# A change to a kernel

A Trainium2 kernel in raw Bass. Each change is traced through the code before it is run; then its result is given, and at the end why.

## The inputs

From the reference program:

~~~python
kernel_name = 'mk_seq_postln_d2_jaxref_r8_95e276'
~~~

The reference program's inputs, by name, type and shape:

~~~text
L0_attn_x: float32 [4, 512, 128]
L0_attn_ln_g: float32 [128]
L0_attn_ln_b: float32 [128]
L0_attn_W_h: float32 [128, 512]
L0_attn_b_h: float32 [512]
L0_attn_W_qk: float32 [128, 128]
L0_attn_b_qk: float32 [128]
L0_attn_os_gamma: float32 [4, 128]
L0_attn_os_beta: float32 [4, 128]
L0_attn_rel_emb: float32 [32, 1]
L0_attn_W_out: float32 [256, 128]
L0_attn_b_out: float32 [128]
L0_ffn_Wg: float32 [128, 8]
L0_ffn_We: float32 [8, 128, 128]
L1_attn_w_qkv: float32 [384, 128]
L1_attn_wq_map: float32 [8, 8]
L1_attn_bq_map: float32 [8]
L1_attn_wk_map: float32 [8, 8]
L1_attn_bk_map: float32 [8]
L1_attn_w_out: float32 [128, 128]
L1_ffn_bn_gamma: float32 [128]
L1_ffn_bn_beta: float32 [128]
L1_ffn_w_q: float32 [2048, 128]
L1_ffn_keys_p: float32 [8, 32, 2, 128]
L1_ffn_down: float32 [8192, 128]
L1_ffn_up: float32 [8192, 128]
~~~

## The kernel

This version passes the check below. Parts that the changes do not touch are left out, as marked.

~~~python
from contextlib import ExitStack
import numpy as np
import concourse.bass as bass
from concourse import mybir
ALU = mybir.AluOpType
ACT = mybir.ActivationFunctionType
X = mybir.AxisListType.X
F32 = mybir.dt.float32
BF16 = mybir.dt.bfloat16
F16 = mybir.dt.float16
U32 = mybir.dt.uint32
P = 128
EPS = 1e-5
MASKED = -1e30
FEAT_SCALE, SCORE_SCALE = 2.0 ** 12, 2.0 ** 14
WEIGHT_SCALE = 4096.0
class Sem:
    def __init__(self, handle, per=1, start=0):
        self.h, self.per, self.start, self.seen = handle, per, start, 0
    def at(self, b, k):
        return b * self.per + (k + self.start)
def wait(eng, s, b, k=None):
    eng.wait_ge(s.h, s.at(b, s.per if k is None else k))
def wait_last(eng, s, b):
    assert s.start
    eng.wait_ge(s.h, s.at(b, 0))
class Shared:
    pass
def bucket_of(rel, buckets=32, max_dist=128):
    nb = buckets // 2
    n, exact = abs(rel), nb // 2
    if n < exact:
        return n + (nb if rel < 0 else 0)
    large = np.log(np.float32(n) / np.float32(exact)) / np.float32(np.log(max_dist / exact)) * np.float32(nb - exact)
    return min(exact + int(large), nb - 1) + (nb if rel < 0 else 0)
def bucket_runs(group):
    row = [bucket_of(m - (group - 1)) for m in range(2 * group - 1)]
    runs, i = [], 0
    while i < len(row):
        j = i + 1
        step = row[j] - row[i] if j < len(row) and row[j] - row[i] in (0, 1) else 0
        while j < len(row) and row[j] - row[j - 1] == step:
            j += 1
        runs.append((i, j - i, row[i], step))
        i = j
    return runs
def build(nc, x, ln_g, ln_b, W_h, b_h, W_qk, b_qk, os_gamma, os_beta, rel_emb, W_out, b_out, Wg, We,
          w_qkv, wq_map, bq_map, wk_map, bk_map, w_out, bn_gamma, bn_beta, w_q, keys_p, down, up, out):
    B, N, D = x.shape
    HID = W_h.shape[1] // 2
    EC = HID // P
    GROUP = 32
    T = N // P
    E = Wg.shape[1]
    HEADS, HD = D // wq_map.shape[0], wq_map.shape[0]
    QUADS = HEADS // 4
    NH, NK, _, KD = keys_p.shape
    K = 8
    SETS = 2 * NH
    EH = NK * NK // P
    PAIRS = T // 2
    ctx = ExitStack()
    with ctx:
        def sb(name, shape, dt=F32):
            return ctx.enter_context(nc.sbuf_tensor(name, shape, dt))
        def sem(name, per=1):
            s = Sem(ctx.enter_context(nc.semaphore(name)), per)
            return s
        psum = ctx.enter_context(nc.psum_tensor("psum", [P, 8, 512], F32))
        bank = [psum[:, i, :] for i in range(8)]
        ident = sb("ident", [P, P])
# ... lines 72 to 102 left out
        rel_row = nc.dram_tensor("rel_row", [2 * GROUP], F32, kind="Internal").ap()
# ... lines 104 to 109 left out
        def load(eng, group, dst, src):
            load_count[group] = load_count.get(group, 0) + 1
            eng.dma_start(dst, src, allow_slow_non_contiguous=True).then_inc(loaded[group].h, 16)
        def arrived(eng, group):
            eng.wait_ge(loaded[group].h, 16 * load_count[group])
        def col(v):
            return v.rearrange("(p a) -> p a", a=1)
        def rows(v, n=P):
            return bass.AP(v.tensor, v.offset, [[0, n]] + [list(s) for s in v.ap])
        def bc(ap, shape):
            return ap.broadcast_to(shape)
        setup_sb = ExitStack()
        wqn = setup_sb.enter_context(nc.sbuf_tensor("wqn", [P, SETS, P], F32))
        keysn = setup_sb.enter_context(nc.sbuf_tensor("keysn", [P, 2, 2, KD], F32))
        keys_t = setup_sb.enter_context(nc.sbuf_tensor("keys_t", [P, 2, 2, P], F32))
        downn = setup_sb.enter_context(nc.sbuf_tensor("downn", [P, EH, P], F32))
        iota_u = setup_sb.enter_context(nc.sbuf_tensor("iota_u", [P, P], F32))
        with nc.Block() as block:
# ... lines 128 to 165 left out
            @block.gpsimd
            def _(pool):
                nc.gpsimd.memset(ident[:], 0.0)
                nc.gpsimd.memset(minus_half[:], -0.5)
# ... lines 170 to 174 left out
                nc.gpsimd.iota(iota_u[:], pattern=[[1, P]], base=0, channel_multiplier=0,
                               allow_small_or_imprecise_dtypes=True).then_inc(consts.h, 1)
                pool.wait_ge(consts.h, 1)
                nc.gpsimd.affine_select(ident[:], ident[:], pattern=[[-1, P]], compare_op=ALU.not_equal, fill=1.0,
                                        base=0, channel_multiplier=1)
# ... lines 180 to 191 left out
                nc.gpsimd.affine_select(same_quad[:], same_quad[:], pattern=[[-32, 4]], compare_op=ALU.is_ge,
                                        fill=0.0, base=0, channel_multiplier=1).then_inc(consts.h, 1)
                pool.wait_ge(consts.h, 2)
                nc.gpsimd.affine_select(same8[:], same8[:], pattern=[[HD, HEADS], [0, HD]], compare_op=ALU.is_ge,
                                        fill=0.0, base=HD - 1, channel_multiplier=-1)
# ... lines 197 to 199 left out
            def _(dve):
# ... lines 201 to 211 left out
                for i in range(2):
                    nc.vector.tensor_tensor(maps_bd[:, i], same8[:],
                                            bc(bank[0][:, HD * i:HD * i + HD].unsqueeze(1), [P, HEADS, HD]),
                                            ALU.mult).then_inc(dset.h, 1)
                dve.wait_ge(setup_mm.h, 2)
                nc.vector.tensor_copy(wcomb[:], bank[2][:, 0:3 * P])
# ... lines 218 to 231 left out
            def _(pe):
# ... lines 233 to 242 left out
                nc.tensor.transpose(bank[2][:, 2 * P:3 * P], wqkv[:, 2, :], ident[:])
                nc.tensor.transpose(bank[2][:, 3 * P:4 * P], wout1[:], ident[:]).then_inc(setup_mm.h, 1)
                arrived(pe, "keys")
                for a in range(2):
# ... lines 247 to 265 left out
        shared.B, shared.D, shared.E, shared.EC, shared.EH, shared.GROUP = B, D, E, EC, EH, GROUP
        shared.HD, shared.HEADS, shared.HID, shared.K, shared.N, shared.NH = HD, HEADS, HID, K, N, NH
        shared.NK, shared.PAIRS, shared.QUADS, shared.SETS, shared.T, shared.arrived = NK, PAIRS, QUADS, SETS, T, arrived
        shared.b_col, shared.bank, shared.bc, shared.bet, shared.bh_gate, shared.bh_v = b_col, bank, bc, bet, bh_gate, bh_v
        shared.bias_t, shared.bn_b, shared.bn_g, shared.bn_mv, shared.bn_raw, shared.bn_scale = bias_t, bn_b, bn_g, bn_mv, bn_raw, bn_scale
        shared.bout, shared.bqk_col, shared.causal, shared.down_t, shared.dset, shared.g_col = bout, bqk_col, causal, down_t, dset, g_col
        shared.gam, shared.ident, shared.iota_e, shared.iota_hi, shared.iota_k, shared.iota_lo = gam, ident, iota_e, iota_hi, iota_k, iota_lo
# ... lines 273 to 278 left out
def wait_apart(eng, spare, s, value):
    eng.wait_ge(s.h, value)
    eng.sem_inc(spare, 1)
def layer_norm(nc, dve, spare, b, own, stats, mv, rstd, src, dst, tiles, var_ok, rstd_ok, done, ready=None):
    half = tiles // 2
    for i in range(2):
# ... lines 285 to 290 left out
        for u in range(half * i, half * i + half):
            wait_apart(dve, spare, own, own.at(b, own.seen - half + u - half * i + 1))
            ins = nc.vector.bn_aggr(mv[:, u, :], stats[:, u, :])
        ins.then_inc(own.h, 1)
# ... lines 295 to 303 left out
def layers_loop(nc, v):
    B, N, D, T, E, EC, HID = v.B, v.N, v.D, v.T, v.E, v.EC, v.HID
    HEADS, HD, QUADS, GROUP = v.HEADS, v.HD, v.QUADS, v.GROUP
    bank, psum, ident, bc, arrived = v.bank, v.psum, v.ident, v.bc, v.arrived
    Y_BANK = (2, 6, 0, 4)
    VW = HD + 1
    ctx = ExitStack()
    with ctx:
        def sb(name, shape, dt=F32):
            return ctx.enter_context(nc.sbuf_tensor(name, shape, dt))
        primed = []
        def sem(name, per=1, start=0):
            s = Sem(ctx.enter_context(nc.semaphore(name)), per, start)
            if start:
                primed.append(s)
            return s
# ... lines 320 to 397 left out
        with nc.Block() as block:
            @block.gpsimd
            def _(pool):
                for s in primed:
                    pool.sem_inc(s.h, 1)
                nc.gpsimd.memset(vparts[:], 0.0).then_inc(pads.h, 1)
                pool.wait_ge(pads.h, 1)
                nc.gpsimd.memset(vparts[:, :, :, 0, HD:VW], 1.0).then_inc(pads.h, 1)
                arrived(pool, "l0")
                def inverse_root(b, k):
                    for i in range(2):
                        q = slice(T // 2 * i, T // 2 * (i + 1))
                        wait(pool, var_ok, b, 2 * k - 1 + i)
                        nc.gpsimd.tensor_tensor(rstd[:, q], rstd[:, q], bc(v.minus_half[:].unsqueeze(1), [P, T // 2, 1]),
                                                ALU.pow).then_inc(rstd_ok.h, 1)
                with pool.Fori(0, B) as b:
                    inverse_root(b, 1)
                    wait_last(pool, x1_ok, b)
                    wait_apart(pool, spare, v.x_in, v.x_in.at(b, 16))
                    xs = v.xall[:, bass.ds(b * T, T), :]
                    nc.gpsimd.tensor_tensor(xres[:], xs, xs, ALU.add).then_inc(xres_ok.h, 1)
                    wait(pool, xres_ok, b, 1)
                    nc.gpsimd.tensor_tensor(xres[:], xres[:], bc(v.bout[:].unsqueeze(1), [P, T, P]), ALU.add)\
                        .then_inc(xres_ok.h, 1)
                    wait_last(pool, out_mm, b)
                    wait_apart(pool, spare, qk_ok, qk_ok.at(b, 1))
                    for h in (1, 3):
                        nc.gpsimd.tensor_scalar(heads_t[:, h, :], qk_t[:], v.gam[:, h:h + 1], v.bet[:, h:h + 1],
                                                ALU.mult, ALU.add).then_inc(lin_ok.h, 1)
                    for k in (2, 3):
                        inverse_root(b, k)
                    for i in range(2):
                        rows = slice(2 * HEADS * 2 * i, 2 * HEADS * 2 * (i + 1))
                        wait(pool, min_ok, b, i + 1)
                        nc.gpsimd.tensor_tensor(pe_in[:, rows, 1, :], bc(pmin[:, rows].unsqueeze(2), [P, 4 * HEADS, HD]),
                                                pm[:, 2 * i:2 * i + 2].rearrange("p t h d -> p (t h) d"),
                                                ALU.subtract).then_inc(neg_ok.h, 1)
                    wait(pool, v1_ok, b)
                    nc.gpsimd.tensor_tensor(vrest[:].rearrange("p t (h d) -> p t h d", d=HD), values[:],
                                            vparts[:, :, :, 0, 0:HD], ALU.subtract).then_inc(vrest_ok.h, 1)
                    wait(pool, v2_ok, b)
                    nc.gpsimd.tensor_tensor(vparts[:, :, :, 2, 0:HD], vrest[:].rearrange("p t (h d) -> p t h d", d=HD),
                                            vparts[:, :, :, 1, 0:HD], ALU.subtract).then_inc(v3_ok.h, 1)
                    for u in range(T):
                        for g in range(1, 4):
                            wait(pool, shi_ok, b, 4 * u + g + 1)
                            nc.gpsimd.tensor_tensor(s_lo[:, u % 2, g, :], masked[u % 2][:, g, :], s_hi[:, u % 2, g, :],
                                                    ALU.subtract).then_inc(slo_ok.h, 1)
                        if u == 0:
                            wait(pool, st1_ok, b)
                            nc.gpsimd.tensor_tensor(state_flat, state_flat, part[0], ALU.subtract)\
                                .then_inc(st_rest.h, 1)
                            wait(pool, st2_ok, b)
                            nc.gpsimd.tensor_tensor(part[2], state_flat, part[1], ALU.subtract).then_inc(st3_ok.h, 1)
                    inverse_root(b, 4)
                    wait_apart(pool, spare, x3_ok, x3_ok.at(b, T))
                    nc.gpsimd.tensor_copy(v.x3[:, bass.ds(b * T, T), :], x3b[:]).then_inc(x3_kept.h, 1)
            @block.scalar
            def _(act):
                nc.scalar.copy(ident16[:], ident[:]).then_inc(ident16_ok.h, 1)
                act.wait_ge(pads.h, 2)
                arrived(act, "l0")
                with act.Fori(0, B) as b:
# ... lines 461 to 476 left out
                    wait(act, link_mm, b)
                    nc.scalar.copy(link[:].rearrange("p t d -> p (t d)"), bank[7][:]).then_inc(link_ok.h, 1)
                    wait(act, kv_mm, b)
                    nc.scalar.mul(kv[:], bank[0][:, 0:HID], 1.0 / N).then_inc(kv_ok.h, 1)
                    wait(act, x1t_mm, b)
                    nc.scalar.copy(x1t[:], bank[4][:]).then_inc(x1t_ok.h, 1)
                    wait(act, shift_ok, b)
                    nc.scalar.activation(gate[:], gate[:], ACT.Exp).then_inc(exp_ok.h, 1)
                    wait(act, x2t_mm, b)
                    nc.scalar.copy(x2t[:], bank[4][:]).then_inc(x2t_ok.h, 1)
                    for i in range(2):
                        wait(act, pm_ok, b, i + 1)
# ... lines 489 to 491 left out
                    wait(act, v_ok, b)
                    nc.scalar.copy(vparts[:, :, :, 0, 0:HD], values[:]).then_inc(v1_ok.h, 1)
                    for i in range(2):
                        rows = slice(4 * HEADS * i, 4 * HEADS * (i + 1))
# ... lines 496 to 498 left out
                    for i in range(2):
# ... lines 500 to 509 left out
                        for u in (2 * i, 2 * i + 1):
                            wait(act, ft_mm, b, u + 1)
                            q = 4 + 2 * (u % 2)
                            nc.scalar.mul(q_hi[:, u].rearrange("p c t -> p (c t)"), bank[q], FEAT_SCALE)\
                                .then_inc(qhi_ok.h, 1)
                            nc.scalar.copy(k_t[:, u].rearrange("p c t -> p (c t)"), bank[q + 1]).then_inc(ft_ok.h, 1)
                    for u in range(T):
                        for g in range(4):
                            wait(act, masked_ok, b, 4 * u + g + 1)
                            if u >= 2 and g == 0:
                                wait(act, num_mm, b, u - 1)
                            nc.scalar.copy(s_hi[:, u % 2, g, :], masked[u % 2][:, g, :]).then_inc(shi_ok.h, 1)
                        if u == 0:
                            wait(act, st_ok, b)
                            nc.scalar.copy(part[0], state_flat).then_inc(st1_ok.h, 1)
                            wait(act, st_rest, b)
                            nc.scalar.copy(part[1], state_flat).then_inc(st2_ok.h, 1)
                    wait(act, yt_mm, b)
                    nc.scalar.copy(yt[:], bank[2]).then_inc(yt_ok.h, 1)
                    wait(act, x3t_mm, b)
                    nc.scalar.copy(v.x3t[:, bass.ds(b * N, N)], bank[4][:]).then_inc(x3t_ok.h, 1)
            @block.vector
            def _(dve):
                def step(ins, plain=False):
                    ins.then_inc(own.h, 1)
                    own.seen += 1
                    if plain:
                        wait_apart(dve, spare, own, own.at(bb, own.seen))
                    else:
                        dve.wait_ge(own.h, own.at(bb, own.seen))
                def norm(src, dst, done):
                    layer_norm(nc, dve, spare, bb, own, stats, mv, rstd, src, dst, T, var_ok, rstd_ok, done)
# ... lines 542 to 544 left out
                with dve.Fori(0, B) as b:
# ... lines 546 to 557 left out
                    for h in (0, 2):
                        nc.vector.tensor_scalar(heads_t[:, h, :], qk_t[:], v.gam[:, h:h + 1], v.bet[:, h:h + 1],
                                                ALU.mult, ALU.add).then_inc(quad_ok.h, 1)
                    wait(dve, sim_mm, b)
                    step(nc.vector.scalar_tensor_tensor(sim[:], bank[6][:].rearrange("p (t i) -> p t i", t=T),
# ... lines 563 to 629 left out
                    for i in range(2):
                        rows = slice(4 * HEADS * i, 4 * HEADS * (i + 1))
                        half = pm[:, 2 * i:2 * i + 2].rearrange("p t h d -> p (t h) d")
                        wait(dve, pm_ok, b, i + 1)
                        nc.vector.tensor_reduce(pmin[:, rows], half, X, ALU.min).then_inc(min_ok.h, 1)
                        step(nc.vector.tensor_reduce(pmax[:, rows], half, X, ALU.max))
                        nc.vector.tensor_tensor(pe_in[:, rows, 0, :], half,
                                                bc(pmax[:, rows].unsqueeze(2), [P, 4 * HEADS, HD]),
                                                ALU.subtract).then_inc(pos_ok.h, 1)
                    def low_q(u):
                        wait(dve, qhi_ok, b, u + 1)
                        nc.vector.scalar_tensor_tensor(
                            q_lo[:, u].rearrange("p c t -> p (c t)"), bank[4 + 2 * (u % 2)], FEAT_SCALE,
                            q_hi[:, u].rearrange("p c t -> p (c t)"), ALU.mult, ALU.subtract).then_inc(qlo_ok.h, 1)
                    for i in range(2):
                        rows = slice(4 * HEADS * i, 4 * HEADS * (i + 1))
# ... lines 646 to 655 left out
                        for u in (2 * i, 2 * i + 1):
                            nc.vector.scalar_tensor_tensor(
                                k16[:, u, :, 2 * HD:4 * HD], feat[:, u, 1, :, 0:2 * HD], FEAT_SCALE,
                                k16[:, u, :, 0:2 * HD], ALU.mult, ALU.subtract).then_inc(k16_ok.h, 1)
                    for u in range(2, T):
                        low_q(u)
# ... lines 662 to 678 left out
                    def summed(u):
                        wait(dve, num_mm, b, u + 1)
                        nc.vector.tensor_reduce(
                            sums[:, u], bank[u][:, 0:HEADS * 3 * VW].rearrange("p (h a f) -> p h f a", a=3, f=VW),
                            X, ALU.add).then_inc(sums_ok.h, 1)
                    for u in range(T):
                        for g in range(4):
# ... lines 686 to 690 left out
                            nc.vector.tensor_tensor(
                                masked[u % 2][:, g, :].rearrange("p (c t) -> p c t", c=QUADS),
                                bank[4 + g].rearrange("p (c t) -> p c t", c=QUADS),
                                bc(v.causal[:].unsqueeze(1), [P, QUADS, P]), ALU.mult).then_inc(masked_ok.h, 1)
                        wait(dve, shi_ok, b, 4 * u + 1)
                        nc.vector.tensor_tensor(s_lo[:, u % 2, 0, :], masked[u % 2][:, 0, :], s_hi[:, u % 2, 0, :],
# ... lines 697 to 719 left out
            def _(pe):
# ... lines 721 to 724 left out
                with pe.Fori(0, B) as b:
# ... lines 726 to 798 left out
                    for u in range(T):
# ... lines 800 to 805 left out
                        for c in range(QUADS):
                            nc.tensor.transpose(bank[q][:, P * c:P * c + P],
                                                feat[:, u, 0, 4 * c:4 * c + 4, :].rearrange("p h f -> p (h f)"),
                                                ident[:])
                        wait(pe, k16_ok, b, u + 1)
                        for c in range(QUADS):
# ... lines 812 to 815 left out
                    def products():
                        wait(pe, v3_ok, b)
                        for u in range(T - 1):
                            for c in range(QUADS):
                                at = 4 * 3 * VW * c
                                ins = nc.tensor.matmul(bank[u + 1][:, at:at + 4 * 3 * VW],
                                                       k16[:, u, 4 * c:4 * c + 4, :].rearrange("p h f -> p (h f)"),
                                                       vparts[:, u, 4 * c:4 * c + 4].rearrange("p h a f -> p (h a f)"),
                                                       start=True, stop=True)
                        ins.then_inc(st_mm.h, 1)
                    def scores(u):
# ... lines 827 to 829 left out
                        for g in range(4):
                            if u:
                                wait(pe, masked_ok, b, 4 * (u - 1) + g + 1)
                            r = slice(32 * g, 32 * g + 32)
                            for c in range(QUADS):
                                for q in (q_hi, q_lo):
# ... lines 836 to 838 left out
                    def numerators(u):
# ... lines 840 to 852 left out
                        for g in range(4):
                            for c in range(QUADS):
                                h, q = 4 * c + g, slice(P * c, P * c + P)
                                at = 3 * VW * h
                                nc.tensor.matmul(bank[u][:, at:at + 2 * VW], s_lo[:, u % 2, g, q],
# ... lines 858 to 871 left out
                    for u in range(T):
                        ins = nc.tensor.transpose(bank[2][:, P * u:P * u + P], y[:, u, :], ident[:])
                    ins.then_inc(yt_mm.h, 1)
                    wait(pe, yt_ok, b)
# ... lines 876 to 879 left out
                    for u in range(T):
                        wait(pe, x3_ok, b, u + 1)
                        ins = nc.tensor.transpose(
                            bank[4][:, P * u:P * u + P], x3b[:, u, :], ident[:])
                    ins.then_inc(x3t_mm.h, 1)
OWN_LAYERS = 77
def peer(nc, v):
    B, N, T, NH, NK, K, SETS, EH = v.B, v.N, v.T, v.NH, v.NK, v.K, v.SETS, v.EH
    bank, ident, bc, arrived = v.bank, v.ident, v.bc, v.arrived
    HK = NH * K
    LB = 512 // (2 * EH)
    QB = P // LB
    TILES = B * T
    PAIRS = TILES // 2
    PB = T // 2
    IN_LO = P // NK
    ctx = ExitStack()
    with ctx:
        def sb(name, shape, dt=F32):
            return ctx.enter_context(nc.sbuf_tensor(name, shape, dt))
        def sem(name, per=1):
            return Sem(ctx.enter_context(nc.semaphore(name)), per)
        bn_inv, bn_shift = sb("bn_inv", [P, 1]), sb("bn_shift", [P, 1])
        iota_r = sb("iota_r", [P, K, HK], F16)
        iota_hi4 = sb("iota_hi4", [P, EH, 2], F16)
        ident_h = sb("ident_h", [P, P], F16)
        xn = sb("xn", [P, N])
        keysims = sb("keysims", [P, 4, SETS, NK])
        side, side_i = sb("side", [P, 4, SETS, K]), sb("side_i", [P, 4, SETS, K], U32)
        side_f = sb("side_f", [P, 4, 2, K, NH], F16)
        cand = sb("cand", [P, 2, NH, K, K])
        best, best_i = sb("best", [P, 2, HK]), sb("best_i", [P, 2, HK], U32)
        rc, rc16 = sb("rc", [P, 2, 2, HK], U32), sb("rc16", [P, 2, 2, HK], F16)
        eq = sb("eq", [P, 2, K, 2, HK], F16)
        weight = sb("weight", [P, 2, HK])
        sides_t = sb("sides_t", [P, 2, P], U32)
        w_t, w_hi, w_lo = sb("w_t", [P, P]), sb("w_hi", [P, P], F16), sb("w_lo", [P, P], F16)
        in_lo, lo_t, hi_t = sb("in_lo", [P, P], U32), sb("lo_t", [P, P], F16), sb("hi_t", [P, P], F16)
        hot_lo = sb("hot_lo", [P, P // 2, P, 2], F16)
        hot_hi = sb("hot_hi", [P, P // 2, EH, 2], F16)
        hot_w = sb("hot_w", [P, 2, P // 2, 2, EH, 2], F16)
        hid = sb("hid", [P, 2, T, EH, P])
        mix = sb("mix", [P, 2 * EH, P])
        z4, o4 = sb("z4", [P, 2, 2, P]), sb("o4", [P, 2, 2, P])
        stats, mv, rstd = sb("stats4", [P, 2, 6]), sb("mv4", [P, 2, 2, 2]), sb("rstd4", [P, 2, 2, 1])
        bn_var, bn_pow, bn_own, bn_done = sem("bn_var"), sem("bn_pow"), sem("bn_own"), sem("bn_done")
        tables, ident_ok, zeroed = sem("tables4"), sem("ident_h_ok"), sem("zeroed")
        xn_ok, ksim_mm, ksim_ok = sem("xn_ok"), sem("ksim_mm"), sem("ksim_ok")
        h_mm, h_ok = sem("h_mm", EH), sem("h_ok", EH)
        side_ok, found_ok, side_f_ok = sem("side_ok"), sem("found_ok"), sem("side_f_ok")
        cand_ok, best_ok, rc_ok, rc16_ok = sem("cand_ok"), sem("best_ok"), sem("rc_ok"), sem("rc16_ok")
        eq_is, eq_ok, sig_ok = sem("eq_is"), sem("eq_ok"), sem("sig_ok")
        dec_mm, dec_ok, split_ok = sem("dec_mm"), sem("dec_ok"), sem("split_ok")
        hot_ok, g_mm, mix_ok = sem("hot_ok", QB), sem("g_mm", QB), sem("mix_ok", QB)
        out_mm, z4_ok, var_ok, rstd_ok = sem("out4_mm"), sem("z4_ok"), sem("var4_ok"), sem("rstd4_ok")
        o4_ok, stored = sem("o4_ok"), (sem("stored0", 16), sem("stored1", 16))
        own = sem("dve_own4", 0)
        with nc.Block() as block:
            @block.sync
            def _(sp):
                for p in range(PAIRS):
                    wait(sp, o4_ok, p)
                    sp.dma_start(v.out[p // PB, 2 * P * (p % PB):2 * P * (p % PB + 1), :]
                                 .rearrange("(t p) d -> p t d", p=P), o4[:, p % 2]).then_inc(stored[p % 2].h, 16)
                for s in stored:
                    sp.wait_ge(s.h, 16 * PAIRS // 2)
            @block.gpsimd
            def _(pool):
                def candidates(u):
                    wait(pool, side_ok, u)
                    if u >= 2:
                        wait(pool, best_ok, u - 2)
                    nc.gpsimd.tensor_tensor(
                        cand[:, u % 2], bc(side[:, u % 4, 0:NH, :].unsqueeze(3), [P, NH, K, K]),
                        bc(side[:, u % 4, NH:SETS, :].unsqueeze(2), [P, NH, K, K]), ALU.add).then_inc(cand_ok.h, 1)
                def numbers(u):
                    wait(pool, side_f_ok, u)
                    wait(pool, eq_is, u)
                    hit = eq[:, :, :, u % 2].rearrange("p i r (h k) -> p (i r) h k", k=K)
                    nc.gpsimd.tensor_tensor(
                        hit, hit, bc(side_f[:, u % 4].rearrange("p i r h -> p (i r) h").unsqueeze(3), [P, 2 * K, NH, K]),
                        ALU.mult)\
                        .then_inc(eq_ok.h, 1)
                def root(p):
                    wait(pool, var_ok, p)
                    nc.gpsimd.tensor_tensor(rstd[:, p % 2], rstd[:, p % 2],
                                            bc(v.minus_half[:].unsqueeze(1), [P, 2, 1]), ALU.pow).then_inc(rstd_ok.h, 1)
                pool.wait_ge(bn_var.h, 1)
                nc.gpsimd.tensor_tensor(bn_inv[:], bn_inv[:], v.minus_half[:], ALU.pow).then_inc(bn_pow.h, 1)
                nc.gpsimd.memset(hot_w[:], 0.0).then_inc(zeroed.h, 1)
                for u in (0, 1):
                    candidates(u)
                for p in range(-1, PAIRS):
                    if p + 1 < PAIRS:
                        for u in (2 * p + 2, 2 * p + 3):
                            numbers(u)
                    if p + 2 < PAIRS:
                        for u in (2 * p + 4, 2 * p + 5):
                            candidates(u)
                    if p >= 0:
                        root(p)
            @block.scalar
            def _(act):
                def normed(b):
                    if b:
                        wait(act, ksim_mm, T * b - 1)
                    nc.scalar.activation(xn[:], v.x3t[:, N * b:N * b + N], ACT.Identity, bias=bn_shift[:],
                                         scale=v.bn_scale[:]).then_inc(xn_ok.h, 1)
                def key_scores(u):
                    wait(act, ksim_mm, u)
                    if u >= 4:
                        wait(act, found_ok, u - 4)
                    nc.scalar.copy(keysims[:, u % 4].rearrange("p s k -> p (s k)"), bank[6][:]).then_inc(ksim_ok.h, 1)
                def hidden(b, c):
                    if b >= 2:
                        wait(act, mix_ok, PB * (b - 1) - 1)
                    wait(act, h_mm, b, c + 1)
                    nc.scalar.activation(hid[:, b % 2, :, c, :], bank[7][:].rearrange("p (t l) -> p t l", t=T),
                                         ACT.Gelu).then_inc(h_ok.h, 1)
                def side_numbers(u):
                    wait(act, found_ok, u)
                    if u >= 4:
                        wait(act, eq_ok, u - 4)
                    nc.scalar.copy(side_f[:, u % 4].rearrange("p i r h -> p i h r"),
                                   side_i[:, u % 4].rearrange("p (i h) r -> p i h r", i=2)).then_inc(side_f_ok.h, 1)
                def rows_columns(u):
                    wait(act, rc_ok, u)
                    if u >= 2:
                        wait(act, eq_is, u - 2)
                    nc.scalar.copy(rc16[:, u % 2], rc[:, u % 2]).then_inc(rc16_ok.h, 1)
                def sigmoids(u):
                    wait(act, best_ok, u)
                    if u >= 2:
                        wait(act, dec_mm, u // 2 - 1)
                    nc.scalar.activation(weight[:, u % 2], best[:, u % 2], ACT.Sigmoid).then_inc(sig_ok.h, 1)
                def decoded(p):
                    wait(act, dec_mm, p)
                    if p:
                        wait(act, split_ok, p - 1)
                        wait(act, g_mm, p - 1)
                    nc.scalar.copy(sides_t[:].rearrange("p i l -> p (i l)"), bank[1][:, 0:2 * P])
                    nc.scalar.mul(w_hi[:], bank[1][:, 2 * P:3 * P], WEIGHT_SCALE)
                    nc.scalar.copy(w_t[:], bank[1][:, 2 * P:3 * P]).then_inc(dec_ok.h, 1)
                nc.scalar.copy(ident_h[:], ident[:]).then_inc(ident_ok.h, 1)
                for c in (0, 1):
                    hidden(0, c)
                act.wait_ge(bn_done.h, 1)
                normed(0)
                for u in (0, 1):
                    key_scores(u)
                for u in (0, 1):
                    side_numbers(u)
                for p in range(-1, PAIRS):
                    if p >= 0:
                        decoded(p)
                    if p >= 0 and p + 2 < PAIRS and (p + 2) % PB == 0:
                        normed((p + 2) // PB)
                    for u in (2 * p + 2, 2 * p + 3):
                        if u < TILES:
                            rows_columns(u)
                        if u + 2 < TILES:
                            key_scores(u + 2)
                    if p + 1 < PAIRS:
                        for u in (2 * p + 2, 2 * p + 3):
                            sigmoids(u)
                    if p < 0:
                        for c in range(2, EH):
                            hidden(0, c)
                    elif p // PB + 1 < B:
                        for c in range(EH // PB * (p % PB), EH // PB * (p % PB + 1)):
                            hidden(p // PB + 1, c)
                    if p + 2 < PAIRS:
# ... lines 1052 to 1054 left out
            def _(dve):
                def step(ins):
                    ins.then_inc(own.h, 1)
                    own.seen += 1
                    dve.wait_ge(own.h, own.seen)
                def first_choice(u):
                    wait(dve, ksim_ok, u)
                    for s in range(SETS):
                        ins = nc.vector.max(side[:, u % 4, s, :], keysims[:, u % 4, s, :])
                    ins.then_inc(side_ok.h, 1)
                    wait(dve, side_ok, u)
                    for s in range(SETS):
                        ins = nc.vector.max_index(side_i[:, u % 4, s, :], side[:, u % 4, s, :], keysims[:, u % 4, s, :])
                    ins.then_inc(found_ok.h, 1)
                def second_choice(u):
                    wait(dve, cand_ok, u)
                    for h in range(NH):
                        ins = nc.vector.max(best[:, u % 2, K * h:K * h + K],
                                            cand[:, u % 2, h].rearrange("p r c -> p (r c)"))
                    step(ins)
                    for h in range(NH):
                        ins = nc.vector.max_index(best_i[:, u % 2, K * h:K * h + K], best[:, u % 2, K * h:K * h + K],
                                                  cand[:, u % 2, h].rearrange("p r c -> p (r c)"))
                    ins.then_inc(best_ok.h, 1)
                    wait(dve, best_ok, u)
                    nc.vector.tensor_scalar(rc[:, u % 2, 0, :], best_i[:, u % 2], 3, None, ALU.logical_shift_right)
                    nc.vector.tensor_scalar(rc[:, u % 2, 1, :], best_i[:, u % 2], K - 1, None, ALU.bitwise_and)\
                        .then_inc(rc_ok.h, 1)
                def which_side(u):
                    wait(dve, rc16_ok, u)
                    nc.vector.tensor_tensor(
                        eq[:, :, :, u % 2], bc(rc16[:, u % 2].unsqueeze(2), [P, 2, K, HK]),
                        bc(iota_r[:].unsqueeze(1), [P, 2, K, HK]), ALU.is_equal).then_inc(eq_is.h, 1)
                def one_hots(p):
                    wait(dve, dec_ok, p)
                    if p:
                        wait(dve, g_mm, p - 1)
                    nc.vector.tensor_scalar(in_lo[:], sides_t[:, 0], IN_LO - 1, None, ALU.bitwise_and)
                    step(nc.vector.scalar_tensor_tensor(w_lo[:], w_t[:], WEIGHT_SCALE, w_hi[:], ALU.mult, ALU.subtract))
                    nc.vector.tensor_tensor(hi_t[:], sides_t[:, 0], in_lo[:], ALU.subtract)
                    step(nc.vector.scalar_tensor_tensor(lo_t[:], in_lo[:], float(NK), sides_t[:, 1], ALU.mult, ALU.add))
                    step(nc.vector.tensor_tensor(
                        hot_hi[:], bc(hi_t[:].rearrange("p (j s) -> p j s", s=2).unsqueeze(2), [P, P // 2, EH, 2]),
                        bc(iota_hi4[:].unsqueeze(1), [P, P // 2, EH, 2]), ALU.is_equal))
                    for t in range(2):
                        q = slice(HK * t, HK * t + HK)
                        for i, w in enumerate((w_hi, w_lo)):
                            ins = nc.vector.tensor_tensor(
                                hot_w[q, i, :, t], hot_hi[q],
                                bc(w[q].rearrange("p (j s) -> p j s", s=2).unsqueeze(2), [HK, P // 2, EH, 2]),
                                ALU.mult)
                    ins.then_inc(split_ok.h, 1)
                    if p:
                        normal(p - 1)
                    for q in range(QB):
                        lanes, pairs = slice(LB * q, LB * q + LB), slice(LB // 2 * q, LB // 2 * (q + 1))
                        nc.vector.tensor_tensor(
                            hot_lo[:, pairs],
                            bc(lo_t[:, lanes].rearrange("p (j s) -> p j s", s=2).unsqueeze(2), [P, LB // 2, P, 2]),
                            bc(v.iota_lo[:].unsqueeze(1), [P, LB // 2, P, 2]), ALU.is_equal).then_inc(hot_ok.h, 1)
                def weigh(p):
                    b, at = p // PB, 2 * (p % PB)
                    for q in range(QB):
                        wait(dve, g_mm, p, q + 1)
                        if q == 0:
                            wait(dve, h_ok, b)
                        if q == 0 and p:
                            wait(dve, out_mm, p - 1)
                        lanes = slice(LB * q, LB * q + LB)
                        nc.vector.scalar_tensor_tensor(
                            mix[:, :, lanes], bank[2 + q][:].rearrange("p (l e) -> p e l", e=2 * EH), 1.0 / WEIGHT_SCALE,
                            hid[:, b % 2, at:at + 2, :, lanes].rearrange("p t e l -> p (t e) l"),
                            ALU.mult, ALU.mult).then_inc(mix_ok.h, 1)
                def residual(p):
                    wait(dve, out_mm, p)
                    nc.vector.tensor_tensor(z4[:, p % 2], bank[0][:, 0:2 * P].rearrange("p (t d) -> p t d", t=2),
                                            v.x3[:, 2 * p:2 * p + 2, :], ALU.add).then_inc(z4_ok.h, 1)
                    wait(dve, z4_ok, p)
                    for t in range(2):
                        ins = nc.vector.bn_stats(stats[:, t, :], z4[:, p % 2, t])
                    step(ins)
                    for t in range(2):
                        ins = nc.vector.bn_aggr(mv[:, p % 2, t], stats[:, t, :])
                    step(ins)
                    nc.vector.tensor_scalar(rstd[:, p % 2], mv[:, p % 2, :, 1:2], EPS, None, ALU.add).then_inc(var_ok.h, 1)
                def normal(p):
                    wait(dve, rstd_ok, p)
                    if p >= 2:
                        wait(dve, stored[p % 2], p // 2 - 1)
                    for t in range(2):
                        ins = nc.vector.tensor_scalar(o4[:, p % 2, t], z4[:, p % 2, t], mv[:, p % 2, t, 0:1],
                                                      rstd[:, p % 2, t], ALU.subtract, ALU.mult)
                    ins.then_inc(o4_ok.h, 1)
                arrived(dve, "bn")
                nc.vector.bn_aggr(v.bn_mv[:], v.bn_raw[:].rearrange("p b s -> p (b s)")).then_inc(bn_own.h, 1)
                dve.wait_ge(bn_own.h, 1)
                nc.vector.tensor_scalar(bn_inv[:], v.bn_mv[:, 1:2], EPS, None, ALU.add).then_inc(bn_var.h, 1)
                nc.vector.tensor_copy(iota_r[:], bc(v.iota_k[:].unsqueeze(2), [P, K, HK]))
                nc.vector.tensor_scalar(iota_hi4[:], v.iota_hi[:], float(IN_LO), None, ALU.mult).then_inc(tables.h, 1)
                dve.wait_ge(bn_pow.h, 1)
                nc.vector.tensor_tensor(v.bn_scale[:], bn_inv[:], v.bn_g[:], ALU.mult).then_inc(bn_own.h, 1)
                dve.wait_ge(bn_own.h, 2)
                nc.vector.tensor_tensor(bn_shift[:], v.bn_mv[:, 0:1], v.bn_scale[:], ALU.mult).then_inc(bn_own.h, 1)
                dve.wait_ge(bn_own.h, 3)
                nc.vector.tensor_tensor(bn_shift[:], v.bn_b[:], bn_shift[:], ALU.subtract).then_inc(bn_done.h, 1)
                dve.wait_ge(tables.h, 1)
                dve.wait_ge(zeroed.h, 1)
                for u in (0, 1):
                    first_choice(u)
# ... lines 1164 to 1180 left out
            @block.tensor
            def _(pe):
                def key_scores(u):
                    wait(pe, xn_ok, u // T)
                    if u:
                        wait(pe, ksim_ok, u - 1)
                    nc.tensor.matmul(bank[6][:], xn[:, P * (u % T):P * (u % T) + P],
                                     v.keysim[:].rearrange("p s k -> p (s k)"), start=True, stop=True)\
                        .then_inc(ksim_mm.h, 1)
                def hidden(b, c):
                    if EH * b + c:
                        pe.wait_ge(h_ok.h, EH * b + c)
                    nc.tensor.matmul(bank[7][:], v.down_t[:, c, :], v.x3t[:, N * b:N * b + N],
                                     start=True, stop=True).then_inc(h_mm.h, 1)
                def decoded(p):
                    wait(pe, eq_ok, 2 * p + 1)
                    wait(pe, sig_ok, 2 * p + 1)
                    if p:
                        wait(pe, dec_ok, p - 1)
                    for i in range(2):
                        for r in range(K):
                            nc.tensor.matmul(bank[1][:, P * i:P * i + P],
                                             eq[:, i, r].rearrange("p t k -> p (t k)"), ident_h[:],
                                             start=(r == 0), stop=(r == K - 1))
                    nc.tensor.transpose(bank[1][:, 2 * P:3 * P], weight[:].rearrange("p t k -> p (t k)"), ident[:])\
                        .then_inc(dec_mm.h, 1)
                def gathered(p):
                    for q in range(QB):
                        wait(pe, hot_ok, p, q + 1)
                        if p:
                            wait(pe, mix_ok, p - 1, q + 1)
                        for lane in range(LB * q, LB * q + LB):
                            for i in range(2):
                                c = 2 * EH * (lane % LB)
                                ins = nc.tensor.matmul(
                                    bank[2 + q][:, c:c + 2 * EH], hot_lo[:, lane // 2, :, lane % 2],
                                    hot_w[:, i, lane // 2, :, :, lane % 2].rearrange("p t e -> p (t e)"),
                                    start=(i == 0), stop=(i == 1))
                        ins.then_inc(g_mm.h, 1)
                def outputs(p):
                    wait(pe, mix_ok, p)
                    if p:
                        wait(pe, z4_ok, p - 1)
                    for t in range(2):
                        for e in range(EH):
                            ins = nc.tensor.matmul(bank[0][:, P * t:P * t + P], mix[:, EH * t + e, :],
                                                   v.upw[:, e, :], start=(e == 0), stop=(e == EH - 1))
                    ins.then_inc(out_mm.h, 1)
                arrived(pe, "peer")
                pe.wait_ge(ident_ok.h, 1)
                for c in (0, 1):
                    hidden(0, c)
                for u in (0, 1):
                    key_scores(u)
                for p in range(-1, PAIRS):
# ... lines 1236 to 1241 left out
                    if p < 0:
                        for c in range(2, EH):
                            hidden(0, c)
                    elif p // PB + 1 < B:
                        for c in range(EH // PB * (p % PB), EH // PB * (p % PB + 1)):
                            hidden(p // PB + 1, c)
                    if p >= 0:
                        outputs(p)
_INS = ["L0_attn_x", "L0_attn_ln_g", "L0_attn_ln_b", "L0_attn_W_h", "L0_attn_b_h", "L0_attn_W_qk", "L0_attn_b_qk",
# ... lines 1251 to 1254 left out
def kernel(**inputs):
# ... lines 1256 to 1260 left out
    for name in _INS:
        a = _np.ascontiguousarray(inputs[name])
        arrays[f"in_{name}"] = a
        args.append(nc.dram_tensor(f"in_{name}", a.shape, mybir.dt.from_np(a.dtype), kind="ExternalInput").ap())
    shape = inputs["L0_attn_x"].shape
    args.append(nc.dram_tensor("out_0", shape, F32, kind="ExternalOutput").ap())
# ... lines 1267 to 1270 left out
~~~

## The check

Each version is built for the chip and then run in the instruction-level simulator with its race detector on. The run must end, and the outputs must be finite and agree with the reference within bounds. A version can fail by a data race, a semaphore race, a deadlock, NaN or inf, wrong values, a read of memory that it has not written, or a refusal by the build. The simulator fills memory that was never written with NaN and refuses most reads of bytes that still belong to an earlier tile.

## Change 1, to the kernel above

~~~diff
--- before.py
+++ after.py
@@ -911,9 +911,9 @@
         best, best_i = sb("best", [P, 2, HK]), sb("best_i", [P, 2, HK], U32)
         rc, rc16 = sb("rc", [P, 2, 2, HK], U32), sb("rc16", [P, 2, 2, HK], F16)
         eq = sb("eq", [P, 2, K, 2, HK], F16)
-        weight = sb("weight", [P, 2, HK])
+        weight = sb("weight", [P, 2, 2, HK])
         sides_t = sb("sides_t", [P, 2, P], U32)
-        w_t, w_hi, w_lo = sb("w_t", [P, P]), sb("w_hi", [P, P], F16), sb("w_lo", [P, P], F16)
+        w_t, w_hi, w_lo = sb("w_t", [P, 2, P]), sb("w_hi", [P, 2, P], F16), sb("w_lo", [P, 2, P], F16)
         in_lo, lo_t, hi_t = sb("in_lo", [P, P], U32), sb("lo_t", [P, P], F16), sb("hi_t", [P, P], F16)
         hot_lo = sb("hot_lo", [P, P // 2, P, 2], F16)
         hot_hi = sb("hot_hi", [P, P // 2, EH, 2], F16)
@@ -929,7 +929,7 @@
         side_ok, found_ok, side_f_ok = sem("side_ok"), sem("found_ok"), sem("side_f_ok")
         cand_ok, best_ok, rc_ok, rc16_ok = sem("cand_ok"), sem("best_ok"), sem("rc_ok"), sem("rc16_ok")
         eq_is, eq_ok, sig_ok = sem("eq_is"), sem("eq_ok"), sem("sig_ok")
-        dec_mm, dec_ok, split_ok = sem("dec_mm"), sem("dec_ok"), sem("split_ok")
+        dec_mm, dec_ok, split_ok, hot_w_ok = sem("dec_mm"), sem("dec_ok"), sem("split_ok"), sem("hot_w_ok", 2)
         hot_ok, g_mm, mix_ok = sem("hot_ok", QB), sem("g_mm", QB), sem("mix_ok", QB)
         out_mm, z4_ok, var_ok, rstd_ok = sem("out4_mm"), sem("z4_ok"), sem("var4_ok"), sem("rstd4_ok")
         o4_ok, stored = sem("o4_ok"), (sem("stored0", 16), sem("stored1", 16))
@@ -960,16 +960,32 @@
                         hit, hit, bc(side_f[:, u % 4].rearrange("p i r h -> p (i r) h").unsqueeze(3), [P, 2 * K, NH, K]),
                         ALU.mult)\
                         .then_inc(eq_ok.h, 1)
+                def weighted(p):
+                    wait(pool, split_ok, p)
+                    if p:
+                        wait(pool, g_mm, p - 1)
+                    for half in range(2):
+                        j = slice(P // 4 * half, P // 4 * (half + 1))
+                        lanes = slice(P // 2 * half, P // 2 * (half + 1))
+                        for t in range(2):
+                            for i, w in enumerate((w_hi, w_lo)):
+                                ins = nc.gpsimd.tensor_tensor(
+                                    hot_w[:, i, j, t], hot_hi[:, j],
+                                    bc(w[:, t, lanes].rearrange("p (j s) -> p j s", s=2).unsqueeze(2),
+                                       [P, P // 4, EH, 2]), ALU.mult)
+                        ins.then_inc(hot_w_ok.h, 1)
                 def root(p):
                     wait(pool, var_ok, p)
                     nc.gpsimd.tensor_tensor(rstd[:, p % 2], rstd[:, p % 2],
                                             bc(v.minus_half[:].unsqueeze(1), [P, 2, 1]), ALU.pow).then_inc(rstd_ok.h, 1)
+                nc.gpsimd.memset(weight[:], 0.0).then_inc(zeroed.h, 1)
                 pool.wait_ge(bn_var.h, 1)
                 nc.gpsimd.tensor_tensor(bn_inv[:], bn_inv[:], v.minus_half[:], ALU.pow).then_inc(bn_pow.h, 1)
-                nc.gpsimd.memset(hot_w[:], 0.0).then_inc(zeroed.h, 1)
                 for u in (0, 1):
                     candidates(u)
                 for p in range(-1, PAIRS):
+                    if p >= 0:
+                        weighted(p)
                     if p + 1 < PAIRS:
                         for u in (2 * p + 2, 2 * p + 3):
                             numbers(u)
@@ -1011,16 +1027,18 @@
                     wait(act, best_ok, u)
                     if u >= 2:
                         wait(act, dec_mm, u // 2 - 1)
-                    nc.scalar.activation(weight[:, u % 2], best[:, u % 2], ACT.Sigmoid).then_inc(sig_ok.h, 1)
+                    nc.scalar.activation(weight[:, u % 2, u % 2], best[:, u % 2], ACT.Sigmoid).then_inc(sig_ok.h, 1)
                 def decoded(p):
                     wait(act, dec_mm, p)
                     if p:
                         wait(act, split_ok, p - 1)
-                        wait(act, g_mm, p - 1)
+                        wait(act, hot_w_ok, p - 1)
                     nc.scalar.copy(sides_t[:].rearrange("p i l -> p (i l)"), bank[1][:, 0:2 * P])
-                    nc.scalar.mul(w_hi[:], bank[1][:, 2 * P:3 * P], WEIGHT_SCALE)
-                    nc.scalar.copy(w_t[:], bank[1][:, 2 * P:3 * P]).then_inc(dec_ok.h, 1)
+                    both = bank[1][:, 2 * P:4 * P]
+                    nc.scalar.mul(w_hi[:].rearrange("p t l -> p (t l)"), both, WEIGHT_SCALE)
+                    nc.scalar.copy(w_t[:].rearrange("p t l -> p (t l)"), both).then_inc(dec_ok.h, 1)
                 nc.scalar.copy(ident_h[:], ident[:]).then_inc(ident_ok.h, 1)
+                act.wait_ge(zeroed.h, 1)
                 for c in (0, 1):
                     hidden(0, c)
                 act.wait_ge(bn_done.h, 1)
@@ -1093,17 +1111,10 @@
                     step(nc.vector.scalar_tensor_tensor(w_lo[:], w_t[:], WEIGHT_SCALE, w_hi[:], ALU.mult, ALU.subtract))
                     nc.vector.tensor_tensor(hi_t[:], sides_t[:, 0], in_lo[:], ALU.subtract)
                     step(nc.vector.scalar_tensor_tensor(lo_t[:], in_lo[:], float(NK), sides_t[:, 1], ALU.mult, ALU.add))
-                    step(nc.vector.tensor_tensor(
+                    nc.vector.tensor_tensor(
                         hot_hi[:], bc(hi_t[:].rearrange("p (j s) -> p j s", s=2).unsqueeze(2), [P, P // 2, EH, 2]),
-                        bc(iota_hi4[:].unsqueeze(1), [P, P // 2, EH, 2]), ALU.is_equal))
-                    for t in range(2):
-                        q = slice(HK * t, HK * t + HK)
-                        for i, w in enumerate((w_hi, w_lo)):
-                            ins = nc.vector.tensor_tensor(
-                                hot_w[q, i, :, t], hot_hi[q],
-                                bc(w[q].rearrange("p (j s) -> p j s", s=2).unsqueeze(2), [HK, P // 2, EH, 2]),
-                                ALU.mult)
-                    ins.then_inc(split_ok.h, 1)
+                        bc(iota_hi4[:].unsqueeze(1), [P, P // 2, EH, 2]), ALU.is_equal)\
+                        .then_inc(split_ok.h, 1)
                     if p:
                         normal(p - 1)
                     for q in range(QB):
@@ -1202,11 +1213,15 @@
                             nc.tensor.matmul(bank[1][:, P * i:P * i + P],
                                              eq[:, i, r].rearrange("p t k -> p (t k)"), ident_h[:],
                                              start=(r == 0), stop=(r == K - 1))
-                    nc.tensor.transpose(bank[1][:, 2 * P:3 * P], weight[:].rearrange("p t k -> p (t k)"), ident[:])\
-                        .then_inc(dec_mm.h, 1)
+                    for t in range(2):
+                        ins = nc.tensor.transpose(bank[1][:, P * (2 + t):P * (3 + t)],
+                                                  weight[:, t].rearrange("p t k -> p (t k)"), ident[:])
+                    ins.then_inc(dec_mm.h, 1)
                 def gathered(p):
                     for q in range(QB):
                         wait(pe, hot_ok, p, q + 1)
+                        if q % 2 == 0:
+                            wait(pe, hot_w_ok, p, q // 2 + 1)
                         if p:
                             wait(pe, mix_ok, p - 1, q + 1)
                         for lane in range(LB * q, LB * q + LB):
~~~

### Trace

1. The hunks, in order.
 - Buffers: `weight` becomes [P, 2, 2, HK]; `w_t`, `w_hi` and `w_lo` become [P, 2, P].
 - Semaphores: `hot_w_ok` is new, with per=2.
 - Pool: a new `weighted(p)` writes `hot_w`, waiting on `split_ok` and `g_mm`. The memset moves from `hot_w` to `weight`, goes to the front, and still increments `zeroed`. `weighted(p)` opens each iteration with p >= 0.
 - ACT: `sigmoids` writes `weight[:, u % 2, u % 2]`; `decoded` waits on `hot_w_ok` in place of `g_mm` and reads `bank[1][:, 2 * P:4 * P]`; a wait on `zeroed` is added.
 - DVE: the four `hot_w` products are dropped; `split_ok` moves onto the `hot_hi` write, which loses its `step`.
 - PE: two transposes into bank 1, and in `gathered` a wait on `hot_w_ok` at even q.

2. Sizes. `weight[:].rearrange("p t k -> p (t k)")` was transposed into 128 columns, so HK = 64, and with K = 8, NH = 8 and SETS = 16. `keysims` fills a 512-column bank, so NK = 32. Then EH = 1024/128 = 8, LB = 512/16 = 32, QB = 4, IN_LO = 4. `x3t` fills 512 columns per b, so T = 4 and PB = 2. The growth per partition is 512 (`weight`) + 512 (`w_t`) + 256 + 256 = 1536 bytes. The persistent buffers are left out, so no total can be formed; the growth is small.

3. Does the new layout keep the numbers? Tile t's sigmoid goes to `weight[:, t, t]`, and the other half of `weight[:, t]` stays zero. Transposing the 128 columns of `weight[:, 0]` gives rows 0-63 with tile 0's weights and rows 64-127 zero; `weight[:, 1]` gives the reverse. `hot_w[:, i, j, t] = hot_hi[:, j] * w[:, t, lanes]` is therefore the weight on tile t's rows and zero on the others. The old code produced the same from `hot_w[q, i, :, t]` on a zeroed buffer. `w_lo = w_t * 4096 - w_hi` acts on three equal [P, 2, P] shapes, and zeros give zero. The values agree.

4. Is every byte of `weight` and `hot_w` written before it is read? Pool's first instruction is `nc.gpsimd.memset(weight[:], 0.0).then_inc(zeroed.h, 1)`, and ACT waits for `zeroed` >= 1 before anything that leads to a sigmoid. PE waits on `sig_ok` 2p+1, which ACT raises after that wait, so the zero halves reach PE through ACT. For `hot_w` [P, 2, 64, 2, 8, 2], `weighted` covers i = 0, 1, t = 0, 1 and j = 0-31 and 32-63: everything. The missing `hot_w` memset is not needed.

5. Operands of `weighted`. `hot_w[:, i, j, t]` is [128, 32, 8, 2] with steps 32, 2, 1. `hot_hi[:, j]` is [128, 32, 8, 2]. `w[:, t, lanes]` is 64 columns, split to [128, 32, 2] and broadcast over 8. That is three free dims, all F16, all SBUF, full partitions. The Trainium skill bars GpSimd only from PSUM, and nothing here is in PSUM. Each product is a weight times 0 or 1, so it is exact.

6. PSUM bank 1. The matmuls use columns 0-255 and the transposes 256-383 and 384-511: 512 fp32 columns, exactly one bank. Does a later clear destroy an open group? The Trainium skill's PSUM page says `first_mm` clears bits over the whole bank, not data. Group i = 0 is finished before i = 1 starts, and both before the transposes, so nothing accumulates afterwards. ACT reads after `dec_mm`, which sits on the last transpose, and PE returns only after `dec_ok` p-1, which sits on ACT's last read of the bank. No bank conflict.

7. Pool reading `hot_hi`, `w_hi` and `w_lo`. In `one_hots(p)` the `step` on `w_lo` makes DVE wait for it, and so does the `step` on `lo_t`. `hot_hi` then carries `split_ok`. Pool waits `split_ok` p+1, so `w_lo` and `hot_hi` have landed; `w_hi` comes through ACT's `dec_ok`, which DVE waited for first. Does the removed `step` leave a DVE reader of `hot_hi`? Its only DVE readers were the deleted products. `lo_t`, read by `hot_lo`, has its own `step`. `own.seen` counts inside `step`, so the waits stay consistent.

8. Overwrites for p+1. ACT's `decoded(p+1)` waits `hot_w_ok` at p, i.e. 2p+2, before writing `w_hi` and `w_t`. DVE waits `dec_ok` p+2 before writing `w_lo` and `hot_hi`, so Pool's reads for p are finished. Reads of `sides_t` and `w_t` by DVE are closed by `split_ok`, after their steps. The dropped ACT wait on `g_mm` p-1: `decoded` writes nothing that `gathered` reads, and DVE keeps its own `g_mm` wait before `hot_lo`. `weight` is rewritten only after `wait(act, dec_mm, u // 2 - 1)`, raised by the second transpose.

9. `gathered` against `weighted`. For p = 0: q = 0 waits `hot_w_ok` 1, lanes 0-63 and pairs 0-31 serve q = 0, 1; q = 2 waits 2, pairs 32-63. For p = 1 the values are 3 and 4; for the last p, 2·PAIRS. Only the last of each four Pool products increments. Could an earlier one still be pending? The GPSIMD page says consecutive Pool instructions are no barrier between cores, but each core is FIFO and completion needs all eight cores with writes drained. So the fourth product's completion means every core is past the first three. No Pool product reads another's output. Overwriting `hot_w` for p waits on `g_mm` p-1, 4p. Only Pool increments `hot_w_ok`, so the wait has one source.

10. Does Pool's new blocking order close a cycle? `weighted(p)` needs `split_ok` p, hence `dec_ok` p, hence `dec_mm` p, hence `eq_ok` 2p+1 from `numbers(2p+1)`. That ran in Pool's iteration p-1. `root(p-1)` also precedes it; it needs `residual(p-1)`, which has to come before the `normal(p-1)` inside `one_hots(p)`. `normal(p-1)` stands after `split_ok`. `g_mm` p-1 needs `hot_w_ok` p-1, issued an iteration earlier.
 - ACT's `decoded(p)` needs `hot_w_ok` p-1, also earlier.
 - At p = -1 `weighted` is skipped, so `numbers(0)` and `numbers(1)` start the chain.

11. The DVE loop and six PE lines are left out. DVE's printed waits on Pool are `cand_ok`, `rstd_ok`, `bn_pow` and `zeroed`. Pair p+1's `cand_ok` 2p+3 comes from Pool's iteration p-1, before `weighted(p)`. `which_side(2p+2)` needs `rc16_ok`, which ACT issues after `decoded(p)` and without Pool's iteration p. No printed wait of `one_hots(p)` leads to work behind `weighted(p)`. The exact order in the omitted lines remains unseen.

12. Forecast. No fault was found in shapes, values, first writes, overwrites or counts. The riskiest new access is Pool's read of `hot_hi` and `w_*` while the next pair is prepared; `wait(act, hot_w_ok, p - 1)` together with `wait(dve, dec_ok, p)` closes it. The remaining doubt is a cycle through the omitted loops and the unformed space total. The version is expected to pass.

Verdict before the run: it passes the check (chance of passing: 88 in 100).

### Result

The version passed the check. It also gave the right result on a Trainium2 chip.

## Why change 1 passed

A near version failed with a data race:

~~~text
RaceCondition: Serialization hazard (Pool instruction with Q7 core 4 reading SBUF partitions 64-79 then Pool instruction with Q7 core 0 reading SBUF partitions 64-79): the earlier instruction is Pool instruction #155 and engine Pool is only synchronized with Pool instructions through #153 when the current instruction issues; two Q7 cores both reading, or both writing, the same 16 SBUF partitions at the same time can corrupt data and hang the Pool engine (seen on trn2 hardware). Make the Pool engine wait for the earlier instruction's completion before it issues the current one.
Earlier instruction:
[cut]
~~~

From that version to this one (the hunks that bear on the fault; one other is left out):

~~~diff
--- before.py
+++ after.py
@@ -912,7 +912,7 @@
         rc, rc16 = sb("rc", [P, 2, 2, HK], U32), sb("rc16", [P, 2, 2, HK], F16)
         eq = sb("eq", [P, 2, K, 2, HK], F16)
-        weight = sb("weight", [P, 2, HK])
+        weight = sb("weight", [P, 2, 2, HK])
         sides_t = sb("sides_t", [P, 2, P], U32)
-        w_t, w_hi, w_lo = sb("w_t", [P, P]), sb("w_hi", [P, P], F16), sb("w_lo", [P, P], F16)
+        w_t, w_hi, w_lo = sb("w_t", [P, 2, P]), sb("w_hi", [P, 2, P], F16), sb("w_lo", [P, 2, P], F16)
         in_lo, lo_t, hi_t = sb("in_lo", [P, P], U32), sb("lo_t", [P, P], F16), sb("hi_t", [P, P], F16)
         hot_lo = sb("hot_lo", [P, P // 2, P, 2], F16)
@@ -969,10 +969,9 @@
                         lanes = slice(P // 2 * half, P // 2 * (half + 1))
                         for t in range(2):
-                            q = slice(HK * t, HK * t + HK)
                             for i, w in enumerate((w_hi, w_lo)):
                                 ins = nc.gpsimd.tensor_tensor(
-                                    hot_w[q, i, j, t], hot_hi[q, j],
-                                    bc(w[q, lanes].rearrange("p (j s) -> p j s", s=2).unsqueeze(2),
-                                       [HK, P // 4, EH, 2]), ALU.mult)
+                                    hot_w[:, i, j, t], hot_hi[:, j],
+                                    bc(w[:, t, lanes].rearrange("p (j s) -> p j s", s=2).unsqueeze(2),
+                                       [P, P // 4, EH, 2]), ALU.mult)
                         ins.then_inc(hot_w_ok.h, 1)
                 def root(p):
@@ -980,7 +979,7 @@
                     nc.gpsimd.tensor_tensor(rstd[:, p % 2], rstd[:, p % 2],
                                             bc(v.minus_half[:].unsqueeze(1), [P, 2, 1]), ALU.pow).then_inc(rstd_ok.h, 1)
+                nc.gpsimd.memset(weight[:], 0.0).then_inc(zeroed.h, 1)
                 pool.wait_ge(bn_var.h, 1)
                 nc.gpsimd.tensor_tensor(bn_inv[:], bn_inv[:], v.minus_half[:], ALU.pow).then_inc(bn_pow.h, 1)
-                nc.gpsimd.memset(hot_w[:], 0.0).then_inc(zeroed.h, 1)
                 for u in (0, 1):
                     candidates(u)
@@ -1029,5 +1028,5 @@
                     if u >= 2:
                         wait(act, dec_mm, u // 2 - 1)
-                    nc.scalar.activation(weight[:, u % 2], best[:, u % 2], ACT.Sigmoid).then_inc(sig_ok.h, 1)
+                    nc.scalar.activation(weight[:, u % 2, u % 2], best[:, u % 2], ACT.Sigmoid).then_inc(sig_ok.h, 1)
                 def decoded(p):
                     wait(act, dec_mm, p)
@@ -1213,6 +1214,8 @@
                                              eq[:, i, r].rearrange("p t k -> p (t k)"), ident_h[:],
                                              start=(r == 0), stop=(r == K - 1))
-                    nc.tensor.transpose(bank[1][:, 2 * P:3 * P], weight[:].rearrange("p t k -> p (t k)"), ident[:])\
-                        .then_inc(dec_mm.h, 1)
+                    for t in range(2):
+                        ins = nc.tensor.transpose(bank[1][:, P * (2 + t):P * (3 + t)],
+                                                  weight[:, t].rearrange("p t k -> p (t k)"), ident[:])
+                    ins.then_inc(dec_mm.h, 1)
                 def gathered(p):
                     for q in range(QB):
~~~

The easiest place to break is the Pool product in `weighted`, which takes over work that DVE did on halves `q`. The settled rule is that a Pool instruction's Q7 cores count from its operand's start partition. `hot_w[:, i, j, t], hot_hi[:, j]` starts at 0 on all 128 partitions, like the other printed Pool operands in `peer`, so core k always meets the same 16 partitions.

The near version used `hot_hi[q, j]` with `q = slice(HK * t, HK * t + HK)`. For t = 1 that starts at partition 64, so core 0 reads 64-79. A full-width Pool instruction before it reads 64-79 with core 4. The message names exactly these two cores, with Pool synchronized only through #153 when #155 is the earlier instruction. Likely #155 is `candidates(3)` and the later one a t = 1 product of `weighted(0)`: `split_ok` reaches back to `numbers(1)`, but not to the candidates issued after it.

Full-width products need zeros on the other tile's rows. The second axis of `weight`, its zeroing memset, `weight[:, u % 2, u % 2]` and the two transposes supply them.

The trace in hindsight. The forecast was right, but the real hazard was not tested: step 5 notes "full partitions" without asking about start partitions, and step 12 names the read of `hot_hi` and `w_*` during the next pair as riskiest. The near run points to the start partition.

Step 5's "bars GpSimd only from PSUM" holds for memories, but it is not the only rule on Pool operands: the GPSIMD page also demands a wait when another core wrote the partitions read. Step 2 is false in "transposed into 128 columns, so HK = 64": those columns are the input's partitions; 2·HK fills the 128 output partitions, which gives 64.

The growth of 1536 bytes and the semaphore values recount correctly. Step 11 rested on left-out loops. The pass settles the doubts on a cycle and on space.

To carry over. When work on partition halves moves to Pool, check each operand's start partition against earlier Pool instructions not yet waited for, since a start at 64 puts core 0 on partitions that core 4 serves from start 0. A full-width operand with zeros in the unused half keeps the core map fixed.
